# A change to a kernel

A Trainium2 kernel in raw Bass. Each change is traced through the code before it is run; then its result is given, and at the end why.

## The inputs

From the reference program:

~~~python
kernel_name = 'mk_vit_tower_d1_tok_img1024_r4_ce68cd'
~~~

The reference program's inputs, by name, type and shape:

~~~text
x: float32 [16, 256, 64, 2]
L0_tok_log_dt: float32 [256]
L0_tok_inv_A_real: float32 [256, 64]
L0_tok_A_imag: float32 [256, 64]
L0_tok_B_ri: float32 [256, 64, 2]
L0_attn_norm1_g: float32 [256]
L0_attn_norm1_b: float32 [256]
L0_attn_qkv_w: float32 [768, 256]
L0_attn_proj_w: float32 [256, 256]
L0_attn_proj_b: float32 [256]
L0_attn_norm2_g: float32 [256]
L0_attn_norm2_b: float32 [256]
L0_attn_fc1_w: float32 [1024, 256]
L0_attn_fc1_b: float32 [1024]
L0_attn_fc2_w: float32 [256, 1024]
L0_attn_fc2_b: float32 [256]
L0_ffn_Wq: float32 [256, 256]
L0_ffn_routers: float32 [255, 256]
L0_ffn_leaf_keys: float32 [256, 256]
L0_ffn_leaf_values: float32 [256, 256]
L0_ffn_Wout_w: float32 [256, 256]
L0_ffn_Wout_b: float32 [256]
~~~

## The kernel

This version passes the check below. Parts that the changes do not touch are left out, as marked.

~~~python
from contextlib import ExitStack
import concourse.bass as bass
from concourse import mybir
ALU = mybir.AluOpType
ACT = mybir.ActivationFunctionType
F32 = mybir.dt.float32
F32R = mybir.dt.float32r
P = 128
B, H, N, L = 16, 256, 64, 256
D = L
KD = D // P
HALVES = H // P
# ... lines 13 to 16 left out
CH = 16
SUB = 8
CHUNKS = H // CH
PAIRS = CHUNKS // 2
LOGS = 8
# ... lines 22 to 26 left out
TT = 4
GT = TT * P
GROUPS = B * H // GT
CQ = B // TT
LEVELS = 8
LEAVES = 256
DVE_U = 17
DVE_POWERS = DVE_U + 4 * (LOGS - 1)
DVE_TABLES = DVE_POWERS + 2 + 3 * 6 + 3
# ... lines 36 to 42 left out
CREDIT = 64
def vit_tower(nc, logdt, inv_ar, a_im, b_ri, c_ri, n1g, n1b, qkvT, projT, proj_b, n2g, n2b, fc1T, fc1_b,
              fc2T, fc2_b, wq, routersT, leafT, woutT, wout_b, consts, out):
    with ExitStack() as ctx:
# ... lines 47 to 51 left out
        cursor = [-(-nc.sbuf_base // 32) * 32]
        def sb(name, shape, dt=F32):
            t = nc.alloc_sbuf_tensor_at(name, shape, dt, offset=cursor[0])
            cursor[0] += size(shape)
            return t
# ... lines 57 to 60 left out
        def sem(name):
            s = ctx.enter_context(nc.semaphore(name))
            return s
        def lsem(name):
            s = sem(name)
            sems.append(s)
            return s
        h0 = sb("h0", [P, HALVES, B, D])
# ... lines 69 to 84 left out
        cursor[0] = prods_at
# ... lines 86 to 88 left out
        cursor[0] = shared
# ... lines 90 to 95 left out
        cursor[0] = weights_end
# ... lines 97 to 101 left out
        rest_at = cursor[0]
        cursor[0] = setup_at
# ... lines 104 to 111 left out
        cursor[0] = rest_at
# ... lines 113 to 115 left out
        craw = sb("craw", [P, 2, 2, CH, B])
        wt = sb("wt", [P, 2, CH, B])
        tokev = sb("tokev", [P, 2, CH // 4, P])
# ... lines 119 to 123 left out
        xh = sb("xh", [P, TT, D])
        bst1 = sb("bst1", [P, TT, 6])
        mv1 = sb("mv1", [P, TT, 2])
        pst1 = sb("pst1", [P, 7, TT])
        yh, yl = (sb(f"y{x}", [P, KD, GT], F32R) for x in "hl")
        qe = sb("qe", [P, KD, GT])
        qr = sb("qr", [P, KD, GT])
# ... lines 131 to 134 left out
        kvraw = sb("kvraw", [P, B, KD, P + 1])
        kvs = sb("kvs", [P, KD, P + 1])
        phase1_end = cursor[0]
        tab_at = cursor[0]
        cursor[0] = tab_at
        cursor[0] = phase1_end - size([P, KD, P + 1]) - size([P, B, KD, P + 1])
# ... lines 141 to 145 left out
        assert cursor[0] <= phase1_end
        cursor[0] = weights_end
        qf = sb("qf", [P, KD, TT, P])
        x1 = sb("x1", [P, TT, D])
        att = sb("att", [P, TT, D])
# ... lines 151 to 156 stand in the diff
        gf = sb("gf", [P, 2, GT])
        gh, gl = (sb(f"g{x}", [P, 2, GT], F32R) for x in "hl")
        r2 = sb("r2", [P, 2, TT, D])
# ... lines 160 to 162 left out
        x4Th, x4Tl = (sb(f"x4T{x}", [P, KD, GT], F32R) for x in "hl")
        th = sb("th", [P, TT, LEAVES])
        lpA = sb("lpA", [P, TT, LEAVES // 2])
        lpB = sb("lpB", [P, TT, LEAVES])
        lTh, lTl = (sb(f"lT{x}", [P, KD, GT], F32R) for x in "hl")
        outb = sb("outb", [P, TT, D])
        bst2 = sb("bst2", [P, TT, 6])
        mv2 = sb("mv2", [P, TT, 2])
        pst2 = sb("pst2", [P, 2, TT])
# ... lines 172 to 180 stand in the diff
            return PS[:, b, 0:w]
        h0s = nc.dram_tensor("h0_scratch", [H, B, 2, P], F32, kind="Internal").ap()
        qs = nc.dram_tensor("q_scratch", [KD, P, HALVES, B * P], F32, kind="Internal").ap()
        ld_tab, ld_qkv, ld_const, ld_w2 = sem("ld_tab"), sem("ld_qkv"), sem("ld_const"), sem("ld_w2")
        act_tab, dve_set, pool_set, pe_set = sem("act_tab"), sem("dve_set"), sem("pool_set"), sem("pe_set")
        act_set = sem("act_set")
        cld = [lsem(f"cld{i}") for i in range(2)]
        c2done = lsem("c2done")
        wdone = lsem("wdone")
        vdone = lsem("vdone")
# ... lines 191 to 197 stand in the diff
        qst = [lsem(f"qst{i}") for i in range(KD)]
        kvmm, kvact, kdone = lsem("kvmm"), lsem("kvact"), lsem("kdone")
        ksmm, ksum0, ksum1 = lsem("ksmm"), lsem("ksum0"), lsem("ksum1")
        qfd = lsem("qfd")
        attmm, attdone, attT, attTh, attTl = (lsem(x) for x in ("attmm", "attdone", "attT", "attTh", "attTl"))
        x1done, x1b = lsem("x1done"), lsem("x1b")
        prmm, x2done, v2done, xh2done = (lsem(x) for x in ("prmm", "x2done", "v2done", "xh2done"))
        x2T, x2Thd, x2Tld, r2done = (lsem(x) for x in ("x2T", "x2Thd", "x2Tld", "r2done"))
        f1mm, gact, gldone, f2mm = (lsem(x) for x in ("f1mm", "gact", "gldone", "f2mm"))
        h1done, v4done, x4done, o1done = (lsem(x) for x in ("h1done", "v4done", "x4done", "o1done"))
        x4T, x4Thd, x4Tld, gtmm = (lsem(x) for x in ("x4T", "x4Thd", "x4Tld", "gtmm"))
        thdone, tree, lT, lThd, lTld = (lsem(x) for x in ("thdone", "tree", "lT", "lThd", "lTld"))
        lvmm, outdone, outst = (lsem(x) for x in ("lvmm", "outdone", "outst"))
# ... lines 211 to 213 left out
        def three(pe, dst, ah, al, bh, bl, start, stop, **kw):
            pe.matmul(dst, ah, bh, start=start, stop=False, **kw)
            pe.matmul(dst, al, bh, start=False, stop=False, **kw)
            return pe.matmul(dst, ah, bl, start=False, stop=stop, **kw)
        @block.sync
        def _(sp):
            sp.dma_start(ldt[:, :], logdt.unsqueeze(0).to_broadcast([P, H])).then_inc(ld_tab, 16)
            for r in range(2):
                rows = slice(r * N, (r + 1) * N)
                sp.dma_start(iar[rows, :], inv_ar).then_inc(ld_tab, 16)
                sp.dma_start(aim[rows, :], a_im).then_inc(ld_tab, 16)
                sp.dma_start(btab[rows, 0, :], b_ri[r]).then_inc(ld_tab, 16)
                sp.dma_start(btab[rows, 1, :], b_ri[1 - r]).then_inc(ld_tab, 16)
            sp.dma_start(const[:, :], consts).then_inc(ld_const, 16)
            for n, v in enumerate((n1g, n1b, n2g, n2b)):
                sp.dma_start(nrm[:, n, :], v).then_inc(ld_const, 16)
            sp.dma_start(fc1bias[:, :], fc1_b).then_inc(ld_const, 16)
            sp.dma_start(qkvraw[:, :, :], qkvT.rearrange("(k p) o -> p k o", p=P)).then_inc(ld_qkv, 16)
            for s in sems:
                sp.sem_inc(s, CREDIT)
            def load_c(it, par):
                n = 2 * it + par
                sp.wait_ge(c2done, CREDIT + 2 * (n - 1))
                sp.dma_start(craw[:, par, 0, :, :], c_ri[:, :, bass.ds(n * CH, CH), :].rearrange(
                    "r n h c -> (r n) h c")).then_inc(cld[par], 16)
# ... lines 239 to 249 stand in the diff
                for cq in range(CQ):
# ... lines 251 to 274 stand in the diff
                             (leafraw, leafT), (woutraw, woutT)):
# ... lines 276 to 289 stand in the diff
                    sp.dma_start(qf[:, k, :, :].rearrange("p (h x) t -> p h (x t)", h=HALVES),
                                 qs[k, :, :, bass.ds(g * 2 * P, 2 * P)]).then_inc(qfd, 16)
            def store_out(g):
                sp.wait_ge(outdone, CREDIT + 2 * (g + 1))
# ... lines 294 to 304 stand in the diff
        @block.gpsimd
        def _(pool):
# ... lines 307 to 313 left out
            pool.wait_ge(dve_set, DVE_U)
            link(pool.tensor_copy(Er[:, :, 1], pw[:, 0, 0, :]))
            link(pool.tensor_copy(Ei[:, :, 1], pw[:, 0, 1, :]))
            for j, m in ((1, 2), (2, 4)):
                pool.wait_ge(dve_set, DVE_U + 4 * j)
                wr, wi = (pw[:, j, x, :].unsqueeze(2).to_broadcast([P, H, m]) for x in range(2))
# ... lines 320 to 326 left out
                link(pool.tensor_tensor(ei2, ei2, t, ALU.add))
            assert count[0] == POOL_TABLES, count[0]
            def rotate(it, par):
                n = 2 * it + par
                pool.wait_ge(c2done, CREDIT + 2 * (n + 1))
                ur, ui = (u128[:, x, bass.ds(n * CH, CH)].unsqueeze(2).to_broadcast([P, CH, B]) for x in range(2))
                one, two = (W[:, par, r, :, :, 0] for r in range(2))
                d1, d2 = (W[:, par, r, :, :, 1] for r in range(2))
                k = CREDIT + 6 * n
                pool.wait_ge(wdone, k)
                pool.wait_ge(tokmm, CREDIT + 2 * (n - 1))
                apart(pool)
                pool.tensor_tensor(d1, one, ur, ALU.mult).then_inc(wdone, 1)
                pool.tensor_tensor(wt[:, 0, :, :], two, ui, ALU.mult).then_inc(wdone, 1)
                pool.tensor_tensor(d2, two, ur, ALU.mult).then_inc(wdone, 1)
                pool.tensor_tensor(wt[:, 1, :, :], one, ui, ALU.mult).then_inc(wdone, 1)
                pool.wait_ge(wdone, k + 2)
                pool.tensor_tensor(d1, d1, wt[:, 0, :, :], ALU.add).then_inc(wdone, 1)
                pool.wait_ge(wdone, k + 4)
                pool.tensor_tensor(d2, d2, wt[:, 1, :, :], ALU.subtract).then_inc(wdone, 1)
            def scales(half, cq):
                u = half * CQ + cq
                pool.wait_ge(st1, CREDIT + 8 * (u + 1))
                pool.wait_ge(xh1, CREDIT + 6 * u)
                k = CREDIT + 7 * u
                v = mv1[:, :, 1]
                apart(pool)
                pool.tensor_scalar(pst1[:, 0, :], v, EPS, None, ALU.add).then_inc(r1done, 1)
                pool.wait_ge(r1done, k + 1)
                pool.tensor_tensor(pst1[:, 1, :], pst1[:, 0, :], halfpow[:, :], ALU.pow).then_inc(r1done, 1)
                pool.wait_ge(r1done, k + 2)
                pool.tensor_tensor(pst1[:, 2, :], v, pst1[:, 1, :], ALU.mult).then_inc(r1done, 1)
                pool.wait_ge(r1done, k + 3)
                pool.tensor_tensor(pst1[:, 3, :], pst1[:, 2, :], pst1[:, 1, :], ALU.mult).then_inc(r1done, 1)
                pool.wait_ge(r1done, k + 4)
                apart(pool)
                pool.tensor_scalar(pst1[:, 4, :], pst1[:, 3, :], EPS, None, ALU.add).then_inc(r1done, 1)
                pool.wait_ge(r1done, k + 5)
                pool.tensor_tensor(pst1[:, 5, :], pst1[:, 4, :], halfpow[:, :], ALU.pow).then_inc(r1done, 1)
                pool.wait_ge(r1done, k + 6)
                pool.tensor_tensor(pst1[:, 6, :], pst1[:, 5, :], pst1[:, 1, :], ALU.mult).then_inc(r1done, 1)
            pool.wait_ge(dve_set, DVE_POWERS)
# ... lines 369 to 381 stand in the diff
                pool.wait_ge(x1done, CREDIT + 4 * (g + 1))
                pool.tensor_tensor(x1[:, :, :], x1[:, :, :], rows(pbias), ALU.add).then_inc(x1b, 1)
            def rstd(g, stats, per, mv, pst, used, uses, done):
# ... lines 385 to 387 left out
                pool.tensor_scalar(pst[:, 0, :], mv[:, :, 1], EPS, None, ALU.add).then_inc(done, 1)
                pool.wait_ge(done, CREDIT + 2 * g + 1)
                pool.tensor_tensor(pst[:, 1, :], pst[:, 0, :], halfpow[:, :], ALU.pow).then_inc(done, 1)
            def residual(g):
                pool.wait_ge(h1done, CREDIT + 10 * (g - 1))
                r = r2[:, bass.ds(g % 2, 1), :, :].rearrange("p o t d -> p (o t) d")
                h = h0[:, :, bass.ds(2 * g, 2), :].rearrange("p h c d -> p h (c d)")
                x = x2[:, :, :].rearrange("p (h c) d -> p h (c d)", h=HALVES)
                r_ = r.rearrange("p (h c) d -> p h (c d)", h=HALVES)
                apart(pool)
                pool.tensor_tensor(r_, h, x, ALU.add).then_inc(r2done, 1)
                pool.wait_ge(r2done, CREDIT + 2 * g + 1)
                apart(pool)
                pool.tensor_tensor(r, r, rows(fc2bias), ALU.add).then_inc(r2done, 1)
            def out_bias(g):
                pool.wait_ge(h1done, CREDIT + 10 * (g + 1))
                pool.wait_ge(outdone, CREDIT + 2 * g)
                pool.tensor_tensor(o1[:, :, :], h1[:, :, :], rows(woutbias), ALU.add).then_inc(o1done, 1)
            def turn(it, a, m):
                if a:
                    add_proj_bias(it)
                    rstd(it, x2done, 10, mv2, pst2, xh2done, 4, v2done)
# ... lines 410 to 419 left out
        def _(act):
# ... lines 421 to 423 left out
            def operands(it, par):
                n = 2 * it + par
                act.wait_ge(cld[par], CREDIT + 48 * (it + 1))
                act.wait_ge(tokmm, CREDIT + 2 * (n - 1))
                act.activation(W[:, par, 0, :, :, 0], craw[:, par, 0, :, :], ACT.Copy).then_inc(c2done, 1)
                act.activation(W[:, par, 1, :, :, 0], craw[:, par, 1, :, :], ACT.Copy, scale=sgn[:, 0:1]).then_inc(
                    c2done, 1)
            def token_out(it, par):
                n = 2 * it + par
                act.wait_ge(tokmm, CREDIT + 2 * (n + 1))
                act.wait_ge(h0st[par], CREDIT + 16 * it)
                act.activation(tokev[:, par, :, :], bank(par), ACT.Copy).then_inc(tokout, 1)
            def y_high(half, cq):
                u = half * CQ + cq
                act.wait_ge(yT, CREDIT + u + 1)
                act.wait_ge(kvmm, CREDIT + TT * u)
                for k in range(KD):
                    act.activation(yh[:, k, :], bank(2 + k), ACT.Copy).then_inc(yhd, 1)
            def q_parts(half, cq):
                u = half * CQ + cq
                for o in range(KD):
                    act.wait_ge(qmm, CREDIT + KD * u + o + 1)
                    act.wait_ge(qst[o], CREDIT + 16 * u)
                    act.activation(qe[:, o, :], bank(4 + o), ACT.Exp, bias=qbias[:, o:o + 1]).then_inc(qact, 1)
                    act.activation(qr[:, o, :], bank(4 + o), ACT.Relu, bias=qbias[:, o:o + 1]).then_inc(qact, 1)
            def kv_parts(half, cq):
                u = half * CQ + cq
                for t in range(TT):
                    b = (6, 4, 5, 6)[t]
                    act.wait_ge(kvmm, CREDIT + TT * u + t + 1)
                    act.wait_ge(kdone, CREDIT + TT * u + t - 1)
                    act.wait_ge(ksmm, CREDIT + TT * u + t - 1)
                    act.activation(ke[:, t % 2, :], PS[:, b, 0:D], ACT.Exp).then_inc(kvact, 1)
# ... lines 457 to 486 stand in the diff
            act.activation(fc1h[:, :, :], fc1raw[:, :, :], ACT.Copy).then_inc(act_set, 1)
            act.activation(fc2h[:, :, :], fc2raw[:, :, :], ACT.Copy).then_inc(act_set, 1)
            act.activation(projh[:, :, :], projraw[:, :, :], ACT.Copy).then_inc(act_set, 1)
            act.wait_ge(pe_set, 5)
            for k in range(KD):
                act.activation(gateh[:, k, :], PS[:, 4 + k, 0:LEAVES], ACT.Copy).then_inc(act_set, 1)
# ... lines 493 to 498 stand in the diff
                for k in range(KD):
                    act.activation(dst(k), bank(b + k), ACT.Copy).then_inc(done, 1)
# ... lines 501 to 508 left out
            def turn(it, a, m, f):
# ... lines 510 to 515 left out
                if a:
                    high(lambda k: aTh[:, k, :], 4, attT, it, prmm, it, attTh)
# ... lines 518 to 521 left out
                if f:
                    act.wait_ge(gtmm, CREDIT + it - 1)
                    act.wait_ge(tree, CREDIT + 16 * (it - 2))
                    for b in range(2):
                        act.activation(th[:, 2 * b:2 * b + 2, :], bank(6 + b), ACT.Tanh, scale=0.5).then_inc(
                            thdone, 1)
                mlp(4)
                mlp(5)
                if a:
                    high(lambda k: x2Th[:, bass.ds(par, 1), k, :].rearrange("p o t -> p (o t)"), 4, x2T, it,
# ... lines 532 to 543 left out
        def _(dve):
            count = [0]
            def link(ins):
                count[0] += 1
                ins.then_inc(dve_set, 1)
                dve.wait_ge(dve_set, count[0])
# ... lines 550 to 567 left out
            link(dve.scalar_tensor_tensor(nr, zr, 1.0, omz, ALU.add, ALU.mult))
# ... lines 569 to 571 left out
            assert count[0] == DVE_U, count[0]
# ... lines 573 to 579 left out
            assert count[0] == DVE_POWERS, count[0]
            link(dve.tensor_scalar(X[:, :, 0], btab[:, 0, :], sgn[:, 1:2], None, ALU.mult))
            link(dve.tensor_scalar(Y[:, :, 0], btab[:, 1, :], -2.0, None, ALU.mult))
            for j, m in ((3, 1), (4, 2), (5, 4), (6, 8)):
                wr, wi = (pw[:, j, x, :].unsqueeze(2).to_broadcast([P, H, m]) for x in range(2))
# ... lines 585 to 587 left out
                tt(x_, x_, t, ALU.add)
# ... lines 589 to 593 left out
            assert count[0] == DVE_TABLES, count[0]
            def products(it, par):
                for s in range(2):
                    q = 2 * (2 * it + par) + s
                    dve.wait_ge(tokmm, CREDIT + q - 1)
                    x = X[:, bass.ds(q * SUB, SUB), :].unsqueeze(3).to_broadcast([P, SUB, NA, NE])
                    for r, e in enumerate((Er, Ei)):
# ... lines 601 to 622 stand in the diff
            def y_low(half, cq):
                u = half * CQ + cq
                dve.wait_ge(kvmm, CREDIT + TT * u)
                for k in range(KD):
                    dve.wait_ge(yhd, CREDIT + KD * u + k + 1)
                    dve.tensor_tensor(yl[:, k, :], bank(2 + k), yh[:, k, :].bitcast(F32),
                                      ALU.subtract).then_inc(yld, 1)
            def q_elu(half, cq):
                u = half * CQ + cq
                for o in range(KD):
                    dve.wait_ge(qact, CREDIT + 2 * (KD * u + o + 1))
                    dve.scalar_tensor_tensor(qe[:, o, :], qe[:, o, :], 1.0, qr[:, o, :], ALU.min,
                                             ALU.add).then_inc(qdone, 1)
            def k_elu(half, cq, t):
                n = TT * (half * CQ + cq) + t
                dve.wait_ge(kvact, CREDIT + 3 * n + 2)
                dve.wait_ge(ksmm, CREDIT + n - 1)
                dve.scalar_tensor_tensor(kt[:, t % 2, :], ke[:, t % 2, :], 1.0, kr[:, t % 2, :], ALU.min,
                                         ALU.add).then_inc(kdone, 1)
            def kv_sum(half, cq, t):
                n = TT * (half * CQ + cq) + t
                c = TT * cq + t
                raw = kvraw[:, bass.ds(c, 1), :, :].rearrange("p o k x -> p (o k) x")
# ... lines 646 to 651 left out
                dve.wait_ge(ksum1, k)
                dve.tensor_tensor(kvs[:, :, :], new, raw, ALU.add).then_inc(ksum1, 1)
                dve.wait_ge(ksum1, k + 1)
                m = kvm[:, bass.ds(c, 1), :, :].rearrange("p o k x -> p (o k) x")
                dve.tensor_tensor(m[:, :, 0:P], kvs[:, :, 0:P], mask.unsqueeze(1).to_broadcast([P, KD, P]),
# ... lines 657 to 665 stand in the diff
            dve.wait_ge(pool_set, POOL_TABLES)
            with dve.Fori(0, PAIRS // 2) as it:
                for par in range(2):
                    products(it, par)
            dve.wait_ge(ld_const, 16 * 6)
# ... lines 671 to 676 left out
            assert count[0] == DVE_BCOL
# ... lines 678 to 680 left out
            assert count[0] == DVE_QKV
            dve.wait_ge(act_set, 4)
            tt(qkvl[:, :, :], qkvraw[:, :, :], qkvh[:, :, :].bitcast(F32), ALU.subtract)
# ... lines 684 to 704 stand in the diff
            dve.wait_ge(pe_set, 3)
            tt(fc1bias[:, :], fc1bias[:, :], PS[:, 0, 0:JH], ALU.add)
            for k in range(KD):
                link(dve.tensor_scalar(fc1raw[:, k, :], fc1raw[:, k, :], nrm[:, 2, k:k + 1], None, ALU.mult))
            assert count[0] == DVE_FC1
# ... lines 710 to 715 left out
                tt(gatel[:, k, :], PS[:, 4 + k, 0:LEAVES], gateh[:, k, :].bitcast(F32), ALU.subtract)
            for k in range(KD):
# ... lines 718 to 723 stand in the diff
                dve.wait_ge(attmm, CREDIT + g + 1)
                k = CREDIT + 7 * g
                dve.wait_ge(attdone, k)
                for b in range(3):
                    n = min(3, TT * KD - 3 * b)
                    r = PS[:, 4 + b, 0:n * QW].rearrange("p (r x) -> p r x", x=QW)
                    dve.tensor_scalar(zden[:, 3 * b:3 * b + n, :], r[:, :, P:QW], EPS_ATTN, None,
                                      ALU.add).then_inc(attdone, 1)
# ... lines 732 to 736 left out
                for b in range(3):
                    n = min(3, TT * KD - 3 * b)
                    r = PS[:, 4 + b, 0:n * QW].rearrange("p (r x) -> p r x", x=QW)
                    dve.tensor_tensor(regions[:, 3 * b:3 * b + n, :].rearrange("p r (h e) -> p r h e", h=HPB),
                                      r[:, :, 0:P].rearrange("p r (h e) -> p r h e", h=HPB),
                                      zrec[:, 3 * b:3 * b + n, :].unsqueeze(3).to_broadcast([P, n, HPB, HD]),
                                      ALU.mult).then_inc(attdone, 1)
            def remake_x1(g):
                dve.wait_ge(x2done, CREDIT + 10 * g)
                for t in range(TT):
                    m, r = (mr[:, x, t // 2, bass.ds(2 * g + t % 2, 1)] for x in range(2))
                    dve.tensor_scalar(x1[:, t, :], one_tile(g, t), m, r, ALU.subtract, ALU.mult).then_inc(
                        x1done, 1)
            def low(dst, high, b, used, uses, hdone, g, done):
                dve.wait_ge(used, CREDIT + uses)
                for k in range(KD):
                    dve.wait_ge(hdone, CREDIT + KD * g + k + 1)
                    dve.tensor_tensor(dst(k), bank(b + k), high(k).bitcast(F32), ALU.subtract).then_inc(done, 1)
            def stats(x, bst, mv, done, k):
                dve.wait_ge(done, k)
                for t in range(TT):
                    dve.bn_stats(bst[:, t, :], x[:, t, :]).then_inc(done, 1)
# ... lines 759 to 762 left out
            def residual2(g):
# ... lines 764 to 766 left out
                dve.wait_ge(xh2done, CREDIT + 4 * g)
                for b in range(2):
                    dve.tensor_tensor(x2[:, 2 * b:2 * b + 2, :], PS[:, 4 + b, :].rearrange("p (t d) -> p t d", t=2),
                                      x1[:, 2 * b:2 * b + 2, :], ALU.add).then_inc(x2done, 1)
                stats(x2, bst2, mv2, x2done, CREDIT + 10 * g + 2)
            def normalize(dst, x, mv, pst, g, stats_, scale, used, uses, done):
                dve.wait_ge(stats_, CREDIT + 10 * (g + 1))
                dve.wait_ge(scale, CREDIT + 2 * (g + 1))
                dve.wait_ge(used, CREDIT + uses)
                for t in range(TT):
                    dve.tensor_scalar(dst[:, t, :], x[:, t, :], mv[:, t, 0:1], pst[:, 1, t:t + 1],
                                      ALU.subtract, ALU.mult).then_inc(done, 1)
            def gelu_low(g, j):
                n = JH * g + j
                dve.wait_ge(gact, CREDIT + 2 * (n + 1))
# ... lines 782 to 795 stand in the diff
                    nodes = src[:, :, 0:n]
                    dve.wait_ge(tree, k + 2 * level)
                    dve.scalar_tensor_tensor(pairs[:, :, :, 1], th[:, :, n - 1:2 * n - 1], 1.0, nodes,
                                             ALU.add, ALU.mult).then_inc(tree, 1)
                    dve.wait_ge(tree, k + 2 * level + 1)
                    dve.scalar_tensor_tensor(pairs[:, :, :, 0], nodes, 2.0, pairs[:, :, :, 1],
                                             ALU.mult, ALU.subtract).then_inc(tree, 1)
            def finish(g):
# ... lines 804 to 806 left out
                for b in range(2):
                    dve.tensor_tensor(outb[:, 2 * b:2 * b + 2, :],
                                      PS[:, 6 + b, :].rearrange("p (t d) -> p t d", t=2),
                                      o1[:, 2 * b:2 * b + 2, :], ALU.add).then_inc(outdone, 1)
            def after_mlp(g):
# ... lines 812 to 815 left out
                r = r2[:, bass.ds(g % 2, 1), :, :].rearrange("p o t d -> p (o t) d")
                for b in range(2):
                    dve.tensor_tensor(h1[:, 2 * b:2 * b + 2, :], PS[:, 2 + b, :].rearrange("p (t d) -> p t d", t=2),
                                      r[:, 2 * b:2 * b + 2, :], ALU.add).then_inc(h1done, 1)
                stats(h1, bst4, mv4, h1done, CREDIT + 10 * g + 2)
            def turn(it, a, m, f):
                buf = bass.ds(it % 2, 1)
# ... lines 823 to 833 left out
                if f:
                    low(lambda k: x4Tl[:, k, :], lambda k: x4Th[:, k, :], 6, gtmm, it - 2, x4Thd, it - 2, x4Tld)
# ... lines 836 to 847 stand in the diff
                        4, f1mm, JH * (it - 1), x2Thd, it, x2Tld)
                mlp(6)
# ... lines 850 to 854 left out
                if m:
                    after_mlp(it - 1)
                    normalize(x4, h1, mv4, pst4, it - 1, h1done, v4done, x4T, it - 1, x4done)
            turn(0, True, False, False)
            turn(1, True, True, False)
            with dve.Fori(2, GROUPS) as it:
                turn(it, True, True, True)
            turn(GROUPS, False, True, True)
            turn(GROUPS + 1, False, False, True)
        @block.tensor
        def _(pe):
            def tokens(it, par):
# ... lines 867 to 869 left out
                pe.wait_ge(tokout, CREDIT + n - 1)
                for s in range(2):
                    pe.wait_ge(vdone, CREDIT + 2 * (2 * n + s + 1))
                    for i in range(SUB):
                        h = s * SUB + i
                        rows = slice(32 * (h % 4), 32 * (h % 4) + 32)
                        dst = PS[rows, par, (h // 4) * P:(h // 4 + 1) * P]
                        for r in range(2):
                            w = W[:, par, r, h, :, :].rearrange("p c b -> p (c b)")
                            mm = pe.matmul(dst, w, prods[:, s, r, i, :], start=r == 0, stop=r == 1)
                    mm.then_inc(tokmm, 1)
            def transposes(src, b, done):
# ... lines 882 to 885 left out
            def y_transposes(half, cq):
                u = half * CQ + cq
                pe.wait_ge(xh1, CREDIT + 6 * u + 4)
                pe.wait_ge(yld, CREDIT + KD * u)
                transposes(xh, 2, yT)
            def q_products(half, cq):
                u = half * CQ + cq
                pe.wait_ge(yld, CREDIT + KD * (u + 1))
                pe.wait_ge(yhd, CREDIT + KD * (u + 1))
                for o in range(KD):
                    pe.wait_ge(kvact, CREDIT + 3 * (TT * (u - 1) + 2 + o))
                    for k in range(KD):
                        w = slice(o * P, (o + 1) * P)
                        mm = three(pe, bank(4 + o), qkvh[:, k, w], qkvl[:, k, w], yh[:, k, :], yl[:, k, :],
                                   k == 0, k == KD - 1)
                    mm.then_inc(qmm, 1)
            def kv_products(half, cq, t):
                u = half * CQ + cq
                if t in (0, 3):
                    pe.wait_ge(kvact, CREDIT + 3 * (TT * u + (1 if t else 0)))
                else:
                    pe.wait_ge(qact, CREDIT + 2 * (KD * u + t))
                b = (6, 4, 5, 6)[t]
                pe.matmul(bank(b), onesr[:, :], kvb[:, :], start=True, stop=False)
                for k in range(KD):
                    x = slice(t * P, (t + 1) * P)
                    mm = three(pe, bank(b), yh[:, k, x], yl[:, k, x], qkvh[:, k, D:3 * D], qkvl[:, k, D:3 * D],
                               False, k == KD - 1)
                mm.then_inc(kvmm, 1)
            def kv_sums(half, cq, t):
                n = TT * (half * CQ + cq) + t
                c = TT * cq + t
                pe.wait_ge(kdone, CREDIT + n + 1)
                pe.wait_ge(kvact, CREDIT + 3 * (n + 1))
                if half == 0:
                    pe.wait_ge(ksum0, CREDIT + c)
                else:
                    pe.wait_ge(ksum1, CREDIT + 3 * c)
                for k in range(KD):
# ... lines 925 to 933 stand in the diff
                    kv_sums(half, cq, t)
            with pe.Fori(0, PAIRS // 2) as it:
                for par in range(2):
                    tokens(it, par)
            pe.wait_ge(dve_set, DVE_BCOL)
# ... lines 939 to 944 left out
                    mm = pe.matmul(PS[:, 7, o:o + 1], qkvraw[:, k, o * P:(o + 1) * P], nrm[:, 1, k:k + 1],
                                   start=k == 0, stop=k == KD - 1)
# ... lines 947 to 961 stand in the diff
                for k in range(KD):
                    mm = pe.matmul(PS[:, 0, j:j + 1], fc1raw[:, k, j * P:(j + 1) * P], nrm[:, 3, k:k + 1],
# ... lines 964 to 971 stand in the diff
                                   start=k == 0, stop=k == KD - 1)
            mm.then_inc(pe_set, 1)
            for o in range(KD):
                for k in range(KD):
# ... lines 976 to 985 stand in the diff
                    for k in range(KD):
                        r = t * KD + k
                        kv = kvm[:, bass.ds(2 * g + t % 2, 1), k, :].rearrange("p o x -> p (o x)")
# ... lines 989 to 998 left out
            def fc1(g, j):
# ... lines 1000 to 1005 left out
                buf = bass.ds(g % 2, 1)
# ... lines 1007 to 1022 left out
            def turn(it, a, m, f):
# ... lines 1024 to 1058 left out
                if a:
                    pe.wait_ge(xh2done, CREDIT + 4 * (it + 1))
# ... lines 1061 to 1064 left out
                if f:
                    pe.wait_ge(tree, CREDIT + 16 * (it - 1))
# ... lines 1067 to 1126 left out
~~~

## The check

Each version is built for the chip and then run in the instruction-level simulator with its race detector on. The run must end, and the outputs must be finite and agree with the reference within bounds. A version can fail by a data race, a semaphore race, a deadlock, NaN or inf, wrong values, a read of memory that it has not written, or a refusal by the build. The simulator fills memory that was never written with NaN and refuses most reads of bytes that still belong to an earlier tile.

## Change 1, to the kernel above

~~~diff
--- before.py
+++ after.py
@@ -151,6 +151,10 @@
         zden = sb("zden", [P, TT * KD, HPB])
         zrec = sb("zrec", [P, TT * KD, HPB])
         aTh, aTl = (sb(f"aT{x}", [P, KD, GT], F32R) for x in "hl")
+        pbias = sb("pbias", [P, D])
+        fc2bias = sb("fc2bias", [P, D])
+        woutbias = sb("woutbias", [P, D])
+        assert cursor[0] <= rest_at
         x2 = sb("x2", [P, TT, D])
         xh2 = att
         x2Th, x2Tl = (sb(f"x2T{x}", [P, 2, KD, GT], F32R) for x in "hl")
@@ -172,9 +176,6 @@
         bst4 = sb("bst4", [P, TT, 6])
         mv4 = sb("mv4", [P, TT, 2])
         pst4 = sb("pst4", [P, 2, TT])
-        pbias = sb("pbias", [P, D])
-        fc2bias = sb("fc2bias", [P, D])
-        woutbias = sb("woutbias", [P, D])
         assert max(cursor[0], phase1_end) <= nc.sbuf_usable_end, (cursor[0], phase1_end)
         PS = ps("PS", [P, 8, 512])
         def bank(b, w=512):
@@ -191,7 +192,7 @@
         tokmm = lsem("tokmm")
         tokout = lsem("tokout")
         h0st = [lsem(f"h0st{i}") for i in range(2)]
-        h0ld = sem("h0ld")
+        h0ld, ld_bias = sem("h0ld"), sem("ld_bias")
         st1, r1done, xh1 = lsem("st1"), lsem("r1done"), lsem("xh1")
         yT, yhd, yld = lsem("yT"), lsem("yhd"), lsem("yld")
         qmm, qact, qdone = lsem("qmm"), lsem("qact"), lsem("qdone")
@@ -239,11 +240,6 @@
                 for r in range(2):
                     sp.dma_start(craw[r * N:(r + 1) * N, par, 1, :, :],
                                  c_ri[1 - r, :, bass.ds(n * CH, CH), :]).then_inc(cld[par], 16)
-            def store_h0(it, par):
-                n = 2 * it + par
-                sp.wait_ge(tokout, CREDIT + n + 1)
-                sp.dma_start(h0s[bass.ds(n * CH, CH)].rearrange("(g f) c b a -> (f c b) g a", f=4),
-                             tokev[:, par, :, :]).then_inc(h0st[par], 16)
             def load_h0(half):
                 for par in range(2):
                     sp.wait_ge(h0st[par], CREDIT + 16 * (PAIRS // 2) * (half + 1))
@@ -251,24 +247,9 @@
                     sp.dma_start(h0[:, half, cq * TT:(cq + 1) * TT, :],
                                  h0s[half * P:(half + 1) * P, cq * TT:(cq + 1) * TT].rearrange(
                                      "h c b a -> h c (b a)")).then_inc(h0ld, 16)
-            def store_q(half, cq):
-                u = half * CQ + cq
-                for k in range(KD):
-                    sp.wait_ge(qdone, CREDIT + KD * u + k + 1)
-                    sp.dma_start(qs[k, :, half, bass.ds(cq * GT, GT)], qe[:, k, :]).then_inc(qst[k], 16)
-            with sp.Fori(0, PAIRS // 2) as it:
+            with sp.Fori(0, PAIRS // 2 + 1) as it:
                 for par in range(2):
                     load_c(it, par)
-                for par in range(2):
-                    store_h0(it, par)
-            load_h0(0)
-            with sp.Fori(PAIRS // 2, PAIRS) as it:
-                for par in range(2):
-                    load_c(it, par)
-                for par in range(2):
-                    store_h0(it, par)
-                store_q(0, it - PAIRS // 2)
-            load_h0(1)
             sp.wait_ge(dve_set, DVE_ALL)
             sp.wait_ge(pe_set, 2)
             for dst, src in ((fc1raw, fc1T), (fc2raw, fc2T), (projraw, projT), (wqraw, wq),
@@ -276,14 +257,15 @@
                 sp.dma_start(dst[:, :, :], src.rearrange("(k p) o -> p k o", p=P)).then_inc(ld_w2, 16)
             sp.dma_start(routraw[:, :, 0:LEAVES - 1], routersT.rearrange("(k p) o -> p k o", p=P)).then_inc(
                 ld_w2, 16)
-            with sp.Fori(0, CQ) as cq:
-                store_q(1, cq)
+            load_h0(0)
+            with sp.Fori(PAIRS // 2 + 1, PAIRS) as it:
+                for par in range(2):
+                    load_c(it, par)
+            load_h0(1)
             sp.wait_ge(dve_set, DVE_W2)
             sp.wait_ge(act_set, 11)
             for dst, src in ((pbias, proj_b), (fc2bias, fc2_b), (woutbias, wout_b)):
-                sp.dma_start(dst[:, :], src.unsqueeze(0).to_broadcast([P, D])).then_inc(ld_const, 16)
-            for k in range(KD):
-                sp.wait_ge(qst[k], CREDIT + 16 * GROUPS)
+                sp.dma_start(dst[:, :], src.unsqueeze(0).to_broadcast([P, D])).then_inc(ld_bias, 16)
             def load_q(g):
                 sp.wait_ge(attmm, CREDIT + g)
                 for k in range(KD):
@@ -294,11 +276,17 @@
                 for half in range(HALVES):
                     sp.dma_start(out[bass.ds(2 * g, 2), half * P:(half + 1) * P, :].rearrange("c p d -> p c d"),
                                  outb[:, 2 * half:2 * half + 2, :]).then_inc(outst, 16)
+            for k in range(KD):
+                sp.wait_ge(qst[k], CREDIT + 16 * (CQ + 1))
             load_q(0)
             load_q(1)
-            with sp.Fori(2, GROUPS) as g:
-                load_q(g)
+            for k in range(KD):
+                sp.wait_ge(qst[k], CREDIT + 16 * GROUPS)
+            load_q(2)
+            with sp.Fori(2, GROUPS - 1) as g:
+                load_q(g + 1)
                 store_out(g - 2)
+            store_out(GROUPS - 3)
             store_out(GROUPS - 2)
             store_out(GROUPS - 1)
             sp.wait_ge(outst, CREDIT + 32 * GROUPS)
@@ -369,13 +357,16 @@
             with pool.Fori(0, PAIRS // 2) as it:
                 for par in range(2):
                     rotate(it, par)
-            with pool.Fori(PAIRS // 2, PAIRS) as it:
-                for par in range(2):
-                    rotate(it, par)
-                scales(0, it - PAIRS // 2)
+            scales(0, 0)
+            with pool.Fori(PAIRS // 2, PAIRS - 1) as it:
+                rotate(it, 0)
+                scales(0, it - PAIRS // 2 + 1)
+                rotate(it, 1)
+            for par in range(2):
+                rotate(PAIRS - 1, par)
             with pool.Fori(0, CQ) as cq:
                 scales(1, cq)
-            pool.wait_ge(ld_const, 16 * 9)
+            pool.wait_ge(ld_bias, 16 * 3)
             def rows(bias):
                 return bias[:, :].unsqueeze(1).to_broadcast([P, TT, D])
             def add_proj_bias(g):
@@ -457,30 +448,47 @@
                     act.activation(kr[:, t % 2, :], PS[:, b, 0:D], ACT.Relu).then_inc(kvact, 1)
                     act.activation(vt[:, t % 2, :, 0:P], PS[:, b, D:2 * D].rearrange("p (k c) -> p k c", k=KD),
                                    ACT.Copy).then_inc(kvact, 1)
-            act.wait_ge(dve_set, DVE_TABLES)
+            def store_h0(it, par):
+                n = 2 * it + par
+                act.wait_ge(tokout, CREDIT + n + 1)
+                act.dma_start(h0s[bass.ds(n * CH, CH)].rearrange("(g f) c b a -> (f c b) g a", f=4),
+                              tokev[:, par, :, :]).then_inc(h0st[par], 16)
+            def store_q(half, cq):
+                u = half * CQ + cq
+                for k in range(KD):
+                    act.wait_ge(qdone, CREDIT + KD * u + k + 1)
+                    act.dma_start(qs[k, :, half, bass.ds(cq * GT, GT)], qe[:, k, :]).then_inc(qst[k], 16)
+            act.wait_ge(dve_set, DVE_POWERS)
+            operands(0, 0)
             with act.Fori(0, PAIRS // 2) as it:
-                for par in range(2):
-                    operands(it, par)
-                for par in range(2):
-                    token_out(it, par)
+                operands(it, 1)
+                token_out(it, 0)
+                store_h0(it, 0)
+                operands(it + 1, 0)
+                token_out(it, 1)
+                store_h0(it, 1)
             act.wait_ge(dve_set, DVE_QKV)
             act.activation(qkvh[:, :, :], qkvraw[:, :, :], ACT.Copy).then_inc(act_set, 1)
             act.activation(kvbh[:, :], PS[0:N, 6, :], ACT.Copy).then_inc(act_set, 1)
             act.activation(kvb[0:32, :], PS[0:32, 6, :], ACT.Copy).then_inc(act_set, 1)
             act.activation(qbias[:, :], PS[:, 7, 0:KD], ACT.Copy).then_inc(act_set, 1)
             act.wait_ge(act_set, 4)
-            with act.Fori(PAIRS // 2, PAIRS) as it:
-                for par in range(2):
-                    operands(it, par)
+            def both(it, more):
+                cq = it - PAIRS // 2
+                operands(it, 1)
+                y_high(0, cq)
                 token_out(it, 0)
-                y_high(0, it - PAIRS // 2)
+                store_h0(it, 0)
+                if more:
+                    operands(it + 1, 0)
+                q_parts(0, cq)
                 token_out(it, 1)
-                q_parts(0, it - PAIRS // 2)
-                kv_parts(0, it - PAIRS // 2)
-            with act.Fori(0, CQ) as cq:
-                y_high(1, cq)
-                q_parts(1, cq)
-                kv_parts(1, cq)
+                store_h0(it, 1)
+                store_q(0, cq)
+                kv_parts(0, cq)
+            with act.Fori(PAIRS // 2, PAIRS - 1) as it:
+                both(it, True)
+            both(PAIRS - 1, False)
             act.wait_ge(dve_set, DVE_FC1)
             act.wait_ge(tokmm, CREDIT + 2 * CHUNKS)
             act.wait_ge(vdone, CREDIT + 4 * CHUNKS)
@@ -493,6 +501,11 @@
             for k in range(KD):
                 act.activation(leafh[:, k, :], PS[:, 6 + k, 0:D], ACT.Copy, scale=2.0 ** -LEVELS).then_inc(
                     act_set, 1)
+            with act.Fori(0, CQ) as cq:
+                y_high(1, cq)
+                q_parts(1, cq)
+                store_q(1, cq)
+                kv_parts(1, cq)
             def high(dst, b, made, g, used, uses, done):
                 act.wait_ge(made, CREDIT + g + 1)
                 act.wait_ge(used, CREDIT + uses)
@@ -601,22 +614,24 @@
                         w = e[:, bass.ds(q * SUB, SUB), :].unsqueeze(2).to_broadcast([P, SUB, NA, NE])
                         dve.tensor_tensor(prods[:, s, r, :, :].rearrange("p h (a e) -> p h a e", a=NA), x, w,
                                           ALU.mult).then_inc(vdone, 1)
-            def norm1(half, cq):
+            def tile(half, cq, t):
+                return h0[:, half, bass.ds(cq * TT + t, 1), :].rearrange("p o d -> p (o d)")
+            def norm1_stats(half, cq):
                 u = half * CQ + cq
-                def tile(t):
-                    return h0[:, half, bass.ds(cq * TT + t, 1), :].rearrange("p o d -> p (o d)")
                 dve.wait_ge(xh1, CREDIT + 6 * u)
                 for t in range(TT):
-                    dve.bn_stats(bst1[:, t, :], tile(t)).then_inc(st1, 1)
+                    dve.bn_stats(bst1[:, t, :], tile(half, cq, t)).then_inc(st1, 1)
                 dve.wait_ge(st1, CREDIT + 8 * u + TT)
                 apart(dve)
                 for t in range(TT):
                     dve.bn_aggr(mv1[:, t, :], bst1[:, t, :]).then_inc(st1, 1)
+            def norm1_apply(half, cq):
+                u = half * CQ + cq
                 dve.wait_ge(st1, CREDIT + 8 * (u + 1))
                 dve.wait_ge(r1done, CREDIT + 7 * (u + 1))
                 dve.wait_ge(yT, CREDIT + u)
                 for t in range(TT):
-                    dve.tensor_scalar(xh[:, t, :], tile(t), mv1[:, t, 0:1], pst1[:, 6, t:t + 1],
+                    dve.tensor_scalar(xh[:, t, :], tile(half, cq, t), mv1[:, t, 0:1], pst1[:, 6, t:t + 1],
                                       ALU.subtract, ALU.mult).then_inc(xh1, 1)
                 dve.tensor_copy(mr[:, 0, half, bass.ds(cq * TT, TT)], mv1[:, :, 0]).then_inc(xh1, 1)
                 dve.tensor_copy(mr[:, 1, half, bass.ds(cq * TT, TT)], pst1[:, 1, :]).then_inc(xh1, 1)
@@ -657,9 +672,11 @@
                                   ALU.mult).then_inc(ksum1, 1)
                 dve.tensor_tensor(m[:, :, P:QW], kvs[:, :, P:P + 1].to_broadcast([P, KD, HPB]),
                                   mask8.unsqueeze(1).to_broadcast([P, KD, HPB]), ALU.mult).then_inc(ksum1, 1)
-            def keys(half, cq):
+            def keys(half, cq, more):
                 for t in range(TT):
                     k_elu(half, cq, t)
+                    if t == 0 and more:
+                        norm1_apply(half, cq + 1)
                     if t:
                         kv_sum(half, cq, t - 1)
                 kv_sum(half, cq, TT - 1)
@@ -684,21 +701,21 @@
             tt(kvb[32:N, :], PS[32:N, 6, :], kvbh[32:N, :].bitcast(F32), ALU.subtract)
             assert count[0] == DVE_ALL
             dve.wait_ge(h0ld, 16 * CQ)
-            with dve.Fori(PAIRS // 2, PAIRS) as it:
+            norm1_stats(0, 0)
+            norm1_apply(0, 0)
+            def both(it, more):
                 cq = it - PAIRS // 2
                 products(it, 0)
-                norm1(0, cq)
+                y_low(0, cq)
+                if more:
+                    norm1_stats(0, cq + 1)
+                q_elu(0, cq)
                 products(it, 1)
-                y_low(0, cq)
-                q_elu(0, cq)
-                keys(0, cq)
+                keys(0, cq, more)
+            with dve.Fori(PAIRS // 2, PAIRS - 1) as it:
+                both(it, True)
+            both(PAIRS - 1, False)
             dve.wait_ge(ksum0, CREDIT + B)
-            dve.wait_ge(h0ld, 2 * 16 * CQ)
-            with dve.Fori(0, CQ) as cq:
-                norm1(1, cq)
-                y_low(1, cq)
-                q_elu(1, cq)
-                keys(1, cq)
             dve.wait_ge(ld_w2, 16 * 7)
             link(dve.memset(routraw[:, :, LEAVES - 1:LEAVES], 0.0))
             assert count[0] == DVE_ROUT
@@ -718,6 +735,18 @@
                 link(dve.scalar_tensor_tensor(leafl[:, k, :], PS[:, 6 + k, 0:D], 2.0 ** -LEVELS,
                                               leafh[:, k, :].bitcast(F32), ALU.mult, ALU.subtract))
             assert count[0] == DVE_W2, count[0]
+            dve.wait_ge(h0ld, 2 * 16 * CQ)
+            norm1_stats(1, 0)
+            norm1_apply(1, 0)
+            def second(cq, more):
+                y_low(1, cq)
+                if more:
+                    norm1_stats(1, cq + 1)
+                q_elu(1, cq)
+                keys(1, cq, more)
+            with dve.Fori(0, CQ - 1) as cq:
+                second(cq, True)
+            second(CQ - 1, False)
             def one_tile(g, t):
                 return h0[:, t // 2, bass.ds(2 * g + t % 2, 1), :].rearrange("p o d -> p (o d)")
             def attention(g):
@@ -782,14 +811,16 @@
                 dve.wait_ge(f2mm, CREDIT + n - 1)
                 dve.tensor_tensor(gl[:, j % 2, :], gf[:, j % 2, :], gh[:, j % 2, :].bitcast(F32),
                                   ALU.subtract).then_inc(gldone, 1)
-            def leaf_probabilities(g):
+            def leaf_probabilities(g, first, last):
                 k = CREDIT + 16 * g
-                dve.wait_ge(tree, k)
-                dve.wait_ge(thdone, CREDIT + 2 * (g + 1))
-                dve.wait_ge(lT, CREDIT + g)
-                dve.tensor_scalar(lpA[:, :, 1:2], th[:, :, 0:1], 1.0, None, ALU.add).then_inc(tree, 1)
-                dve.tensor_scalar(lpA[:, :, 0:1], th[:, :, 0:1], -1.0, 1.0, ALU.mult, ALU.add).then_inc(tree, 1)
-                for level in range(1, LEVELS):
+                if first == 0:
+                    dve.wait_ge(tree, k)
+                    dve.wait_ge(thdone, CREDIT + 2 * (g + 1))
+                    dve.wait_ge(lT, CREDIT + g)
+                    dve.tensor_scalar(lpA[:, :, 1:2], th[:, :, 0:1], 1.0, None, ALU.add).then_inc(tree, 1)
+                    dve.tensor_scalar(lpA[:, :, 0:1], th[:, :, 0:1], -1.0, 1.0, ALU.mult, ALU.add).then_inc(
+                        tree, 1)
+                for level in range(max(first, 1), last):
                     n = 2 ** level
                     src, dst = ((lpA, lpB), (lpB, lpA))[level % 2 == 0]
                     pairs = dst[:, :, 0:2 * n].rearrange("p t (n s) -> p t n s", s=2)
@@ -836,12 +867,13 @@
                 mlp(3)
                 if a:
                     residual2(it)
+                    normalize(xh2, x2, mv2, pst2, it, x2done, v2done, attT, it + 1, xh2done)
                 mlp(4)
                 if f:
-                    leaf_probabilities(it - 2)
-                if a:
-                    normalize(xh2, x2, mv2, pst2, it, x2done, v2done, attT, it + 1, xh2done)
+                    leaf_probabilities(it - 2, 0, 6)
                 mlp(5)
+                if f:
+                    leaf_probabilities(it - 2, 6, LEVELS)
                 if a:
                     low(lambda k: x2Tl[:, buf, k, :].rearrange("p o t -> p (o t)"),
                         lambda k: x2Th[:, buf, k, :].rearrange("p o t -> p (o t)"),
@@ -925,9 +957,9 @@
                     mm = pe.matmul(PS[:, 7, k * (P + 1):(k + 1) * (P + 1)], kt[:, t % 2, k * P:(k + 1) * P],
                                    vt[:, t % 2, k, :], start=True, stop=True)
                 mm.then_inc(ksmm, 1)
-            def group(half, cq):
-                q_products(half, cq)
-                kv_products(half, cq, 0)
+            def keys(half, cq, more):
+                if more:
+                    y_transposes(half, cq + 1)
                 for t in range(TT):
                     if t + 1 < TT:
                         kv_products(half, cq, t + 1)
@@ -947,15 +979,18 @@
             mm.then_inc(pe_set, 1)
             pe.wait_ge(dve_set, DVE_ALL)
             pe.wait_ge(act_set, 4)
-            with pe.Fori(PAIRS // 2, PAIRS) as it:
+            def both(it, more):
+                cq = it - PAIRS // 2
                 tokens(it, 0)
-                y_transposes(0, it - PAIRS // 2)
+                q_products(0, cq)
+                kv_products(0, cq, 0)
                 tokens(it, 1)
-                group(0, it - PAIRS // 2)
+                keys(0, cq, more)
+            y_transposes(0, 0)
+            with pe.Fori(PAIRS // 2, PAIRS - 1) as it:
+                both(it, True)
+            both(PAIRS - 1, False)
             pe.wait_ge(ksum0, CREDIT + B)
-            with pe.Fori(0, CQ) as cq:
-                y_transposes(1, cq)
-                group(1, cq)
             pe.wait_ge(ld_w2, 16 * 7)
             pe.wait_ge(tokout, CREDIT + CHUNKS)
             for j in range(JH):
@@ -964,8 +999,7 @@
                                    start=k == 0, stop=k == KD - 1)
             mm.then_inc(pe_set, 1)
             pe.wait_ge(dve_set, DVE_ROUT)
-            pe.wait_ge(kvact, CREDIT + 3 * TT * GROUPS)
-            pe.wait_ge(ksum1, CREDIT + 3 * B)
+            pe.wait_ge(kvact, CREDIT + 3 * TT * CQ)
             for o in range(KD):
                 for k in range(KD):
                     mm = pe.matmul(PS[:, 4 + o, 0:LEAVES], wqraw[:, k, o * P:(o + 1) * P], routraw[:, k, :],
@@ -976,10 +1010,20 @@
                     mm = pe.matmul(PS[:, 6 + o, 0:D], leafraw[:, k, o * P:(o + 1) * P], woutraw[:, k, :],
                                    start=k == 0, stop=k == KD - 1)
             mm.then_inc(pe_set, 1)
+            def second(cq, more):
+                q_products(1, cq)
+                kv_products(1, cq, 0)
+                keys(1, cq, more)
+            y_transposes(1, 0)
+            with pe.Fori(0, CQ - 1) as cq:
+                second(cq, True)
+            second(CQ - 1, False)
             pe.wait_ge(dve_set, DVE_W2)
             pe.wait_ge(act_set, 11)
             def attention(g):
                 pe.wait_ge(qfd, CREDIT + 32 * (g + 1))
+                if type(g) is int and g == 0:
+                    pe.wait_ge(ksum1, CREDIT + 3 * B)
                 pe.wait_ge(x2Tld, CREDIT + KD * g)
                 pe.wait_ge(outdone, CREDIT + 2 * (g - 2))
                 for t in range(TT):
~~~

### Trace

1. Hunks in order.
   - Biases `pbias`, `fc2bias`, `woutbias` move under `assert cursor[0] <= rest_at`, and `ld_bias` replaces `ld_const` for them.
   - `store_h0` and `store_q` move from the SP queue to the ACT queue.
   - SP runs `load_c` for pairs 0..4, then the seven weight loads, `load_h0(0)`, pairs 5..7, `load_h0(1)`. The `load_q`/`store_out` loop is skewed.
   - Pool takes `scales` one group ahead.
   - ACT waits on `DVE_POWERS` instead of `DVE_TABLES`, runs `operands` one ahead, and does second-half work after the weight copies.
   - DVE splits `norm1`, reorders `both`/`second`, splits `leaf_probabilities`, and moves `normalize` up.
   - PE puts `y_transposes` into `keys`, runs the second half after the weight products, and moves the `ksum1` wait to `attention(0)`.

2. Constants: CHUNKS 16, PAIRS 8, CQ 4, GROUPS 8. Credits are omitted below.

3. `load_c`: n=8 waits c2done 14 and n=9 waits 16. ACT performs `operands` 0..8 before its `DVE_QKV` wait, so both are met. `operands(4,0)` needs cld[0] at 48*5 = 240, supplied by the fifth `load_c(.,0)`, which the lengthened loop `PAIRS // 2 + 1` issues. SP then blocks on `DVE_ALL`, which needs act_set 4, and ACT reaches that without further loads. `operands(5,0)` needs pair 5, issued after `load_h0(0)`, whose h0st 64 comes from the four ACT stores per parity. No cycle.

4. Does `operands(it+1,0)` overwrite live W? n=2it+2 waits tokmm 2(2it+1), so chunk 2it has been consumed. `rotate` waits c2done 2(n+1) and wdone. `craw` reload n waits c2done 2(n-1), meaning chunk n-2 was copied. Closed.

5. Token stores on ACT: `store_h0` waits tokout n+1, and `token_out` waits h0st[par] 16*it before rewriting `tokev`, so one store per semaphore is in flight. The Trainium skill's DMA page warns about two DMAs sharing a semaphore; that case does not arise. For q, `q_parts` waits qst[o] 16u before writing `qe`, giving the same result.

6. Middle trip it=5, cq=1.
   - ACT: operands(5,1), y_high, token_out(5,0), store, operands(6,0), q_parts, token_out(5,1), store, store_q, kv_parts.
   - DVE: products(5,0), y_low, stats(2), q_elu, products(5,1), keys.
   - PE: tokens(5,0), q_products, kv_products 0, tokens(5,1), keys.

   `q_products` needs yhd and yld, both earlier. `tokens(5,1)` needs products(5,1), after q_elu, which needs `q_parts`, which precedes `token_out(5,1)`. `store_q` waits qdone from q_elu. No cycle.

7. Could PE's early `y_transposes(half, cq+1)` deadlock? It waits xh1 6u+4 from `norm1_apply`, issued after `k_elu(...,0)`. That needs kvact 3n+2 from ACT's `kv_parts`, which reads kv_products 0, already issued. The apply also needs r1done 7(u+1). Pool `scales(0, it-3)` needs st1 from stats issued before q_elu, and its preceding `rotate(it,0)` needs only earlier copies, its own earlier wdone counts and tokens of earlier chunks. Closed. Banks 2 and 3 are guarded by yld KD*u, which follows yhd per k. `xh` is guarded by yT u. `bst1`/`mv1` are guarded by xh1 6u in `norm1_stats`; `pst1` by the same wait in `scales`.

8. First and last trips: stats and apply (0,0) precede the loop and need h0ld 64. PE's `y_transposes(0,0)` waits for them, Pool's `scales(0,0)` is before `rotate(4,0)`. Pool covers scales 0..3 (it-3 for 4..6 gives 1..3). `both(7, False)` skips the next group. Second half: stats (1,0), then `second` 0..3, matched on ACT, PE and Pool.

9. PSUM around the weight products. Banks 4 to 6: PE waits kvact 3*16 = 48, all first-half kv reads. Bank 7 was read by `kv_sum`; ksum0 B is waited. Bank 0 has tokout 16. Afterwards `q_products(1,0)` overwrites banks 4 and 5. Its wait yld comes from DVE after `leafl`, and DVE itself waited for each weight read through `link`; yhd comes from ACT after its `leafh` copies. The PSUM page gives ACT and DVE queues as strict FIFO. Bank 6 and 7 writes follow on PE. Closed.

10. q loads: `load_q(0)` and `(1)` read columns 0..511 of both halves, which are u=0 and u=4, so the fifth store suffices: `CREDIT + 16 * (CQ + 1)`. Serial stores make that count exact. Loop g=2..6 loads 3..7 and stores 0..4, then 5, 6, 7. load_q(3) needs attention 2, which needs outdone 0; load_q(4) needs attention 3, which needs outdone 2, `finish(0)`, with no earlier store required. Store 0 is issued before load_q(4). No cycle is visible.

11. `attention(0)` is called with an int from `turn(0)`, so the ksum1 48 wait is emitted before the first `kvm` read; PE order covers later groups.

12. Biases: the DMAs come after `DVE_W2` and act_set 11 (4+3+2+2). ACT waits pe_set 5, so PE raw-weight reads are over as well. Pool waits ld_bias 48, three DMAs. `qf` has the same earlier waits. The second half must not use memory between `weights_end` and `rest_at`; its printed buffers `xh`, `yh`, `qe`, `kvraw` are allocated after `rest_at`. Lines 97 to 101 and 104 to 111 are left out. The biases add 3 KiB under `rest_at`; that total cannot be formed.

13. Does loading raw weights before the second token loop hit `W` or the tables? The placement lines are left out. The retained waits `DVE_ALL` and pe_set 2 fit memory of the setup phase. The explicit tokmm and vdone waits before `fc1h` still guard the copies. The same holds for `DVE_POWERS`: W's placement is unprinted, and `sgn` is read by DVE right after that count, so it is written by then.

14. Tree split: levels 1..5, then 6..7; waits k+2*level continue unchanged, 16 increments in total, and parity selects the same buffers. `mlp(5)` between them needs PE's fc1 for 5 before its wait `tree` 16(it-1). The PE lines are left out; ACT places `mlp(5)` before `high(x2T)`, consistent with it. Moved `normalize` needs v2done from Pool's `rstd`, before the rest of its turn, and attT it+1, already met by the projection path.

15. No printed line shows a fault. The riskiest new access is the early transpose into banks 2 and 3 under live key work, closed by `pe.wait_ge(yld, CREDIT + KD * u)`. Residual risk is aliasing in unprinted placement, which would be a race, and PE order around the tree. The forecast is a pass.

Verdict before the run: it passes the check (chance of passing: 77 in 100).

### Result

The version failed with a data race.

~~~text
RaceCondition: Single-core race (core 0)
WRITE(o1_134) without proper synchronization with prior op READ(qe_102) that updates qst0 to 192, but this WRITE only waited on qst0 >= 176. The prior op is SDMA packets on HWDGE queue of Activation (qActDynamicHW) engines 0,1,2,3,4,5,6,7,8,9,10,11,12,13,14,15 (#30 on engine 0).
Prior Instruction I-1278 : ACT DMACopy out=[dt.float32@q_scratch_set:R[Activation_tmp_1276][[4096, 128], [1, 512]], R64[Activation_bcreg1_lo:Activation_bcreg1_hi]] in=[dt.float32@qe_102_set:[[1024, 128], [1, 512]], R64[Activation_bcreg1_lo:Activation_bcreg1_hi]] queue=qActDynamicHW mode=Copy oob_is_err=True cce_op=AluOpType.bypass single_packet=False ant_dge_precooked=True  update:S[qst0]+=16
Current Instruction I-821 :  PL TensorTensor wait:S[outdone]>=64 out=[dt.float32@o1_134_set:[[1024, 128], [1, 1024]]] in=[dt.float32@h1_132_set:[[1024, 128], [1, 1024]], dt.float32@woutbias_124_set:[[256, 128], [0, 4], [1, 256]]] op=AluOpType.add  update:S[o1done]++1
Prior Instruction Traceback:
  File
~~~

## Trying a fix

The message sets Pool's write of `o1`, the `out_bias(0)` add (wait `outdone` >= 64), against an ACT-queue DMA's read of `qe`, so the two tensors share bytes. That store raises `qst0` to 192 = 64 + 16 * 8, the last `store_q(1, 3)`. The write knows only 176 = 64 + 16 * 7, which is ACT's `q_parts` wait at u = 7. Formerly SP awaited 192 before `load_q(0)`, and so ahead of every later buffer. The change awaits 144 there and 192 only before `load_q(2)`. But `out_bias(0)` needs `h1done` of group 0, made in DVE's turn 1, which depends on `load_q(1)` and not on `load_q(2)`. A repair must place both `qst` waits ahead of turn 1's work. Moving them before `load_q(1)` also covers later first writes that may share `qe`, on every engine. The traceback is cut.

~~~diff
--- before.py
+++ after.py
@@ -280,7 +280,7 @@
                 sp.wait_ge(qst[k], CREDIT + 16 * (CQ + 1))
             load_q(0)
-            load_q(1)
             for k in range(KD):
                 sp.wait_ge(qst[k], CREDIT + 16 * GROUPS)
+            load_q(1)
             load_q(2)
             with sp.Fori(2, GROUPS - 1) as g:
~~~

`attention(1)` waits `qfd` 64 + 64, which needs both halves of `load_q(1)`, now issued after `qst` 192. DVE waits its `attmm` before `after_mlp(0)` raises `h1done`, likely in that order in the left-out lines, so `out_bias(0)` follows the last store. `load_q(0)` keeps its early wait. ACT's stores need nothing from SP's later loads, so no cycle appears. Space and counts are unchanged. The remaining risk is another race that this first report hid, in turns 1 or later. Chance of passing: 84 in 100.

The patched version passed the check.

The run confirms that both `qst` waits before `load_q(1)` order the reported write; the patched version was not run on a chip. The patch cures the fault. It gives up issuing `load_q(1)` before the last stores' full count has arrived. "A repair must place both `qst` waits ahead of turn 1's work" is too strong: a Pool wait before `out_bias` would order that pair. That `h1done` depends on `load_q(1)` rests partly on left-out lines. "Ahead of every later buffer" is too wide as well: the old wait stood ahead of `load_q(0)`, but the loads of `pbias`, `fc2bias` and `woutbias` were issued before it.

## Why change 1 failed

The rule that decides the case is that a DMA store may still be reading its SBUF source until its full count has arrived. The Trainium skill's DMA page makes the full completion count the author's only ordering. `cursor[0] = weights_end` lays second-phase buffers over first-phase ones. Before the change, the SP waits for `16 * GROUPS` ahead of `load_q(0)`, one for each `k`, ordered the writes that follow from that load after the last q stores, passed on through `qfd` and attention.

The missing order is real. A write that lands before the store's read could corrupt stored q columns. The write waits for `h1done` of group 0, so that group's attention and MLP precede it; whether a chip ever shows damage is not settled (not run).

The trace in hindsight. Step 10 went wrong. It checked `sp.wait_ge(qst[k], CREDIT + 16 * (CQ + 1))` only for the DRAM columns that `load_q(0)` and `load_q(1)` read, and missed the old wait's second duty of freeing `qe`.

Step 5 tested `qe` reuse only by the next `q_parts`, and the last store has no next one. Step 12 asked whether the second half enters memory below `rest_at`, but never whether phase two enters memory above it. The printed code gave the hint: `assert cursor[0] <= rest_at` stands after the biases and before `x2`, so only buffers up to there are held below `qe`. Step 15 named aliasing as residual and blamed unprinted placement, although the weakened wait was printed. The patched version changes only where SP waits, which bears this reading out.

To carry over. When a wait on a DMA store's semaphore is weakened or moved later, list every buffer laid over the store's source as well as the readers of its destination. Check that each engine writing those bytes is still ordered after the last store's full count.
